# A change to a kernel

A Trainium2 kernel in raw Bass. Each change is traced through the code before it is run; then its result is given, and at the end why.

## The inputs

From the reference program:

~~~python
kernel_name = 'mk_seq_postln_d2_jaxref_r8_3cc907'
~~~

The reference program's inputs, by name, type and shape:

~~~text
L0_attn_x: float32 [4, 512, 128]
L0_attn_w_qkv: float32 [128, 384]
L0_attn_wo: float32 [128, 128]
L0_attn_lambda_q1: float32 [8]
L0_attn_lambda_q2: float32 [8]
L0_attn_lambda_k1: float32 [8]
L0_attn_lambda_k2: float32 [8]
L0_attn_norm_w: float32 [16, 8]
L0_ffn_w_gate: float32 [352, 128]
L0_ffn_w_up: float32 [352, 128]
L0_ffn_w_down: float32 [128, 352]
L1_attn_Wq: float32 [128, 1024]
L1_attn_bq: float32 [1024]
L1_attn_Wk: float32 [128, 256]
L1_attn_bk: float32 [256]
L1_attn_Wv: float32 [128, 256]
L1_attn_bv: float32 [256]
L1_attn_Wo: float32 [1024, 128]
L1_attn_bo: float32 [128]
L1_ffn_Wr: float32 [128, 8]
L1_ffn_br: float32 [8]
L1_ffn_ln_g: float32 [128]
L1_ffn_ln_b: float32 [128]
L1_ffn_W1: float32 [8, 128, 512]
L1_ffn_b1: float32 [8, 512]
L1_ffn_W2: float32 [8, 512, 128]
L1_ffn_b2: float32 [8, 128]
~~~

## The kernel

This version passes the check below. Parts that the changes do not touch are left out, as marked.

~~~python
from contextlib import ExitStack
import concourse.bass as bass
from concourse import mybir
ALU = mybir.AluOpType
ACT = mybir.ActivationFunctionType
AX = mybir.AxisListType.X
F32 = mybir.dt.float32
BF16 = mybir.dt.bfloat16
U32 = mybir.dt.uint32
P = 128
BATCH, T, E = 4, 512, 128
NT = T // P
H0, HD0 = 16, 8
NG = 8
HF = 4
NTERM = 6
Q_PART = (0, 0, 1, 1, 0, 2)
K_PART = (0, 1, 0, 1, 2, 0)
M_ROW = NTERM * 4
# ... lines 20 to 25 left out
PW = 1280
TSTEP, TW = 3 * P, 15 * P
NE, FF1 = 8, 512
LN_EPS = 1e-5
NEG = -1e30
EXPONENT = 0x7F800000
A_LEAD = 13
STEPS = [(s, c) for s in range(-4, 19) for c in range(4)]
def steps(r):
    return STEPS if r < 1 else [(s, c) for s, c in STEPS if s >= -1]
# ... lines 36 to 38 left out
def max_rows_at(s, c):
    return ((s + 1) // 2,) if c == 1 and s % 2 == 1 and -1 <= s <= 13 else ()
MAX_SLOT, ROW_SLOT = {}, {}
# ... lines 42 to 45 left out
        ROW_SLOT[_g] = len(MAX_SLOT) + len(ROW_SLOT)
SLOTS = len(MAX_SLOT) + len(ROW_SLOT)
# ... lines 48 to 55 left out
AV_PARTS = {}
for _m in range(16):
    for _u, _at in enumerate(((_m + 1, 1), (_m + 1, 2), (_m + 1, 3), (_m + 2, 0) if _m % 2 == 0 else (_m + 1, 3))):
# ... lines 59 to 71 stand in the diff
SUM_SCALED = {6: 0, 7: 1, 9: 2, 10: 3}
TURN_LAG, OUT_LAG = 3, 7
V_FIRST, V_END = 5, NV + 4
# ... lines 75 to 83 left out
def banks0(r):
    return {-1: ((0, 1, 5), (2, 3, 6)), 0: ((0, 1, 6), (2, 3, 5))}.get(r, ((0, 1), (2, 3)))
def build(nc, x, w_qkv, wo, lq1, lq2, lk1, lk2, norm_w, w_gate, w_up, w_down,
# ... lines 87 to 92 stand in the diff
            return ctx.enter_context(nc.sbuf_tensor(name, shape, dt))
        def sem(name):
            return ctx.enter_context(nc.semaphore(name))
        cst = sb("cst", [P, P + HF + 1 + NE])
        ident = cst[:, 0:P]
# ... lines 98 to 113 left out
        wo1_sb = sb("wo1_sb", [P, 8, E])
        bqk = sb("bqk", [P, 2, 12])
        bv_sb = sb("bv_sb", [P, NKV * D1])
        bo_sb = sb("bo_sb", [P, E])
# ... lines 118 to 127 stand in the diff
        XP = sb("XP", [P, NT, E])
        ZB = sb("ZB", [P, NT, E])
        ZC = sb("ZC", [P, NT, E])
        xT = sb("xT", [P, T])
        xnT = sb("xnT", [P, T])
# ... lines 133 to 135 left out
        bnB, mvB, stB = sb("bnB", [P, NT, 6]), sb("mvB", [P, NT, 2]), sb("stB", [P, 2, NT])
        bnC, mvC, stC = sb("bnC", [P, NT, 6]), sb("mvC", [P, NT, 2]), sb("stC", [P, 2, NT])
        PROB = sb("PROB", [P, 2 * 4 * PW])
# ... lines 139 to 144 stand in the diff
        masks_in = PROB[:, 7712:8480].rearrange("p (a m n) -> p a m n", a=2, m=3)
        lam_in = PROB[:, 7680:7712].rearrange("p (a n) -> p a n", a=4)
        QREG = sb("QREG", [P, 8 * T])
# ... lines 148 to 150 left out
        hT = QREG[:, 2816:3584].rearrange("p (s c n) -> p s c n", s=2, c=3)
        q_sc = sb("q_sc", [P, 2, 88])
# ... lines 153 to 163 stand in the diff
        rem = RREG[:, 3 * T:5 * T].rearrange("p (c n) -> p c n", c=2)
        qst = sb("qst", [P, NG, T], BF16)
        kst = sb("kst", [P, NG, T], BF16)
# ... lines 167 to 170 left out
        mrow0 = sb("mrow0", [48, P], BF16)
# ... lines 172 to 182 left out
        rt = sb("rt", [P, 5, NT, NE])
        rs1 = sb("rs1", [P, 4, NT])
        ps = ctx.enter_context(nc.psum_tensor("ps", [P, 8, 512], F32))
        first_in, ffn_in, qk_in, weights_in = sem("first_in"), sem("ffn_in"), sem("qk_in"), sem("weights_in")
        setup_act, setup_pe, setup_dve, setup_pool = sem("setup_act"), sem("setup_pe"), sem("setup_dve"), sem("setup_pool")
        act_order, dve_order, pool_order = sem("act_order"), sem("dve_order"), sem("pool_order")
        x_in, xr_in = sem("x_in"), sem("xr_in")
        xn_turned, xnT_ready, proj0 = sem("xn_turned"), sem("xnT_ready"), sem("proj0")
        hi_ready, rem_ready, parts_ready = sem("hi_ready"), sem("rem_ready"), sem("parts_ready")
        parts_out, terms_in, v0_ready = sem("parts_out"), sem("terms_in"), sem("v0_ready")
        slot0_full, slot0_free = sem("slot0_full"), sem("slot0_free")
        parts0_ready, max0_in = sem("parts0_ready"), sem("max0_in")
        s0_ready, exp0_done, av0_done = sem("s0_ready"), sem("exp0_done"), sem("av0_done")
        o0_out, o0_turned, o0_kept = sem("o0_out"), sem("o0_turned"), sem("o0_kept")
        ms_ready, rms_ready, on_ready, y0_ready, att0_sum = (sem("ms_ready"), sem("rms_ready"), sem("on_ready"),
                                                             sem("y0_ready"), sem("att0_sum"))
        varB, stdB, lnB = sem("varB"), sem("stdB"), sem("lnB")
        varC, stdC, lnC = sem("varC"), sem("stdC"), sem("lnC")
        xs_ready, xq_ready, x_turned, xT_ready = sem("xs_ready"), sem("xq_ready"), sem("x_turned"), sem("xT_ready")
        gu_ready, silu_done, hid_done = sem("gu_ready"), sem("silu_done"), sem("hid_done")
        hs_ready, hq_ready, hid_turned, hT_ready = sem("hs_ready"), sem("hq_ready"), sem("hid_turned"), sem("hT_ready")
        down0, ffn_sum = sem("down0"), sem("ffn_sum")
        proj1, v1_ready, rope_ready, qk_ready = sem("proj1"), sem("v1_ready"), sem("rope_ready"), sem("qk_ready")
        a1_ready, max1_done, exp1_done, rcp1_ready = sem("a1_ready"), sem("max1_done"), sem("exp1_done"), sem("rcp1_ready")
        scaled1, scaled1_dve = sem("scaled1"), sem("scaled1_dve")
        turned1, kept1_dve, kept1_act = sem("turned1"), sem("kept1_dve"), sem("kept1_act")
# ... lines 209 to 217 stand in the diff
        def bcast(row, n):
# ... lines 219 to 225 stand in the diff
            for i, w in enumerate((w_gate, w_up)):
                ffn_loads.append((w_in[:, 384 * i:384 * i + 256].rearrange("p (c n) -> p c n", c=2),
                                  w[0:256, :].rearrange("(c p) n -> p c n", p=P)))
                ffn_loads.append((w_in[0:96, 384 * i + 256:384 * i + 384], w[256:FF0, :]))
            for i, v in enumerate((lq1, lk1, lq2, lk2)):
                ffn_loads.append((lam_in[:, i], bcast(v, HD0)))
            ffn_loads.append((nw_sb[:, :], bcast(norm_w, P)))
            qk_loads = [(wq_sb[:, 0], Wq), (wk_in[:, :], Wk)]
            loads = [
                (wo0_sb[:, :], wo), (rope_sb[:, :, :], rope),
                (wv_sb[:, :], Wv), (wo1_sb[:, :, :], Wo.rearrange("(c p) n -> p c n", p=P)),
# ... lines 237 to 248 stand in the diff
            for h in range(2):
                qk_loads.append((bqk[64 * h:64 * h + 64, 0, 8:12], bk_rows))
                for u in range(2):
                    to, of_ = 64 * h + 32 * u, 64 * h + 32 * (1 - u)
                    qk_loads.append((bqk[to:to + 32, 1, 0:8], bq_rows[of_:of_ + 32, :]))
                    qk_loads.append((bqk[to:to + 32, 1, 8:12], bk_rows[32 * (1 - u):32 * (1 - u) + 32, :]))
            def fetch(k):
                if k:
                    sp.wait_ge(xn_turned, k)
                sp.dma_start(ZC[:, :, :], x_rows[k]).then_inc(x_in, 16)
            def fetch_again(k):
                if k:
                    sp.wait_ge(att0_sum, k)
                sp.dma_start(XN[:, :, :], x_rows[k]).then_inc(xr_in, 16)
            def store_parts(k):
                if k:
                    sp.wait_ge(terms_in, 16 * 2 * HF * k)
                for c, part in enumerate((Q_PART, K_PART)):
                    sp.wait_ge(parts_ready, 2 * k + c + 1)
                    for t in range(NTERM):
                        dst = terms_dram[c, t].rearrange("d j g n -> (j g) d n")
                        sp.dma_start(dst, split[:, c, part[t]]).then_inc(parts_out, 16)
                sp.wait_ge(parts_out, 16 * 2 * NTERM * (k + 1))
            def load_terms(k):
                if k:
                    sp.wait_ge(av0_done, 32 * k)
                for c, dst in ((1, kst), (0, qst)):
# ... lines 276 to 287 stand in the diff
            for dst, src in ((cst[:, 0:P], const[:, 0:P]), (cst[:, P:], const[:, 3 * P:]), (wqkv_sb[:, :], w_qkv)):
                sp.dma_start(dst, src).then_inc(first_in, 16)
            fetch(0)
            sp.wait_ge(setup_pool, 2)
            for dst, src in ffn_loads:
                sp.dma_start(dst, src, allow_slow_non_contiguous=True).then_inc(ffn_in, 16)
            for dst, src in qk_loads:
                sp.dma_start(dst, src, allow_slow_non_contiguous=True).then_inc(qk_in, 16)
            n_loads[:] = [len(ffn_loads), len(qk_loads), len(loads)]
            store_parts(0)
            load_terms(0)
            fetch_again(0)
# ... lines 300 to 307 stand in the diff
                    fetch(r + 2)
                    store_parts(r + 2)
                    load_terms(r + 2)
                    fetch_again(r + 2)
            sp.wait_ge(row_out, 16 * BATCH)
        @block.gpsimd
        def _(pool):
            for i in range(2):
                pool.memset(w_in[96:128, 384 * i + 256:384 * i + 384], 0.0).then_inc(setup_pool, 1)
            pool.wait_ge(setup_pool, 2)
            pool.memset(v0[:, :, :, :], 0.0).then_inc(setup_pool, 1)
            pool.memset(kst[:, :, :], 1.0).then_inc(setup_pool, 1)
            pool.memset(eps[:, 0:1], LN_EPS).then_inc(setup_pool, 1)
# ... lines 321 to 327 stand in the diff
                own[0] += 1
            def settle():
                pool.wait_ge(pool_order, own[0])
# ... lines 331 to 340 left out
            def max_parts0(k, g):
                pool.wait_ge(slot0_free, SLOTS * k + MAX_SLOT[16 * g + 15] + 1)
                if g >= 2:
                    pool.wait_ge(slot0_full, SLOTS * k + ROW_SLOT[g - 2] + 1)
                if NG * k + g:
                    pool.wait_ge(parts0_ready, NG * k + g)
                three([mparts0[:, g % 2, 16 * i:16 * i + 16] for i in range(3)], mx0[:, g % 2], mrem0[:, :], parts0_ready)
            def scale_probs(r, v):
                pool.wait_ge(rcp1_ready, NV * r + v + 1)
                w = P * (v % 4 + 1)
                for half in range(1 if v % 4 == 3 else 2):
                    tile = prob1[:, half, P * (v % 4) * (v % 4 + 1) // 2:][:, 0:w]
                    pool.tensor_scalar(tile, tile, rsum1[:, 2 * v + half:2 * v + half + 1], None, ALU.mult).then_inc(scaled1, 1)
            def rope_sum(r, i):
# ... lines 355 to 357 left out
                pool.tensor_tensor(dst, ropeT[:, i % 2, 0], ropeT[:, i % 2, 1], ALU.add).then_inc(qk_ready, 1)
            def quantise(a, c, n, done):
# ... lines 360 to 365 left out
                step(pool.tensor_tensor(a, a, c, ALU.add))
                yield
                settle()
                step(pool.tensor_tensor(a, a, c, ALU.subtract))
                yield
# ... lines 371 to 378 stand in the diff
                for g in range(NG):
                    if k < BATCH:
                        max_parts0(k, g)
                    if hidden and g in (2, 3):
                        if g == 2:
# ... lines 384 to 389 stand in the diff
                        pool.wait_ge(xs_ready, k + 1)
                    next(rounds)
                if nx < BATCH and v in (10, 13):
                    split_next(nx, (v - 10) // 3)
            def attention1(r):
# ... lines 395 to 403 left out
                for v in range(len(SUM_SCALED), V_END):
                    if v < NV:
                        scale_probs(r, v)
                    if v == 10:
                        bow = bo_sb[:, :].rearrange("p (a n) -> p a n", a=1).broadcast_to([P, NT, E])
                        pool.tensor_tensor(X[:, :, :], X[:, :, :], bow, ALU.add).then_inc(bo_added, 1)
# ... lines 410 to 413 left out
            pool.wait_ge(weights_in, 16 * n_loads[2])
# ... lines 415 to 418 left out
        def _(dve):
            own = [0]
            def step(ins):
                ins.then_inc(dve_order, 1)
                own[0] += 1
            def settle():
                dve.wait_ge(dve_order, own[0])
# ... lines 426 to 432 left out
            def setup(ins):
                ins.then_inc(setup_dve, 1)
                n_setup[0] += 1
            def settle_setup():
                dve.wait_ge(setup_dve, n_setup[0])
            def scales(src, a, c, n, step, settle, done=None):
# ... lines 439 to 444 left out
                step(dve.tensor_scalar(r, r, 1.0 - 2.0 ** -24, None, ALU.mult)); settle()
                step(dve.tensor_tensor(blk(a), blk(src), r.rearrange("p (b a) -> p b a", a=1).broadcast_to([P, nb, QB]), ALU.mult)); settle()
                last = dve.tensor_scalar(c.bitcast(U32), a.bitcast(U32), EXPONENT, None, ALU.bitwise_and)
                if done is None:
                    step(last)
# ... lines 450 to 456 stand in the diff
            values_of_next(0, 6)
# ... lines 458 to 463 stand in the diff
            setup(dve.tensor_reduce(lam_s[:, 0:2], lam_w[:, :, :], AX, ALU.add))
            settle_setup()
            lam_at = n_setup[0]
            dve.wait_ge(setup_act, 1)
            setup(dve.scalar_tensor_tensor(lam[:, :], lam_s[:, 2:3], LAMBDA_INIT, lam_s[:, 3:4], ALU.add, ALU.subtract))
# ... lines 469 to 476 left out
            dve.wait_ge(qk_in, 16 * n_loads[1])
# ... lines 478 to 492 left out
            each = lambda t: t.rearrange("p (t a) -> p t a", a=1).broadcast_to([P, NT, NE])
            every = lambda t: t.rearrange("p (a n) -> p a n", a=1).broadcast_to([P, NT, NE])
            tiles = lambda bank: ps[:, bank, :].rearrange("p (t n) -> p t n", t=NT)
# ... lines 496 to 504 left out
            def scale(src, dst, mv, st, std, n, done):
                dve.wait_ge(std, n)
                step(dve.reciprocal(st[:, 1], st[:, 0])); settle()
                for t in range(NT):
                    ins = dve.tensor_scalar(dst[:, t], src[:, t], mv[:, t, 0:1], st[:, 1, t:t + 1], ALU.subtract, ALU.mult)
                    if t < NT - 1:
# ... lines 511 to 517 stand in the diff
                step(dve.tensor_reduce(q_sc[:, 0, at:at + n // QB], blocks(src), AX, ALU.max, apply_absolute_value=True))
            def block_scale(n):
                s, r = q_sc[:, 0, 0:n // QB], q_sc[:, 1, 0:n // QB]
# ... lines 521 to 523 left out
                step(dve.tensor_scalar(r, r, 1.0 - 2.0 ** -24, None, ALU.mult))
            def over_scale(src, a, n, at=0):
                r = q_sc[:, 1, at:at + n // QB].rearrange("p (b a) -> p b a", a=1).broadcast_to([P, n // QB, QB])
# ... lines 527 to 532 stand in the diff
                    dve.wait_ge(xn_turned, min(i + 3, BATCH))
                    dve.wait_ge(bo_added, i + 1)
                    dve.tensor_tensor(ZC[:, :, :], X[:, :, :], tiles(5), ALU.add).then_inc(att1_sum, 1)
                    dve.wait_ge(att1_sum, i + 1)
                    centre(ZC, bnC, mvC, varC)
                if (s, c) == (-1, 3):
                    if i:
# ... lines 540 to 546 stand in the diff
                    dve.wait_ge(logits_ready, i + 1)
                    step(dve.tensor_tensor(L, ps[:, 5, 0:NT * NE].rearrange("p (t n) -> p t n", t=NT), every(br_sb[:, :]), ALU.add)); settle()
                    step(dve.tensor_reduce(top, L, AX, ALU.max)); settle()
                    step(dve.tensor_tensor(IS, L, each(top), ALU.is_equal))
# ... lines 551 to 588 stand in the diff
                    scale(ZC, XP, mvC, stC, stdC, 3 * i + 3, lnC)
            def gated(r, t, bank):
                dve.wait_ge(silu_done, NT * r + t + 1)
                dve.tensor_tensor(hid[:, t], hid[:, t], ps[:, bank + 1, 0:FF0], ALU.mult).then_inc(hid_done, 1)
            def ffn_stream(s, c, r):
# ... lines 594 to 613 left out
                if (s, c) in DOWN_KEEP:
                    t = DOWN_KEEP[s, c]
                    dve.wait_ge(down0, NT * r + t + 1)
                    dve.tensor_tensor(ZB[:, t], XA[:, t], ps[:, 7, 384:512], ALU.add).then_inc(ffn_sum, 1)
# ... lines 618 to 622 left out
            def maxima0(s, c, k):
                max_banks = banks0(k - 1)[1]
                for n in maxima_at(s, c):
                    ga, j, qt = n // 16, n % 4, n % 16 // 4
                    col = 4 * j + qt
                    dve.wait_ge(slot0_full, SLOTS * k + MAX_SLOT[n] + 1)
                    if n % 16 == 0 and NG * k + ga >= 2:
                        dve.wait_ge(parts0_ready, NG * k + ga - 1)
                    dve.tensor_reduce(mx0[:, ga % 2, col:col + 1], ps[:, max_banks[MAX_SLOT[n] % len(max_banks)], :], AX, ALU.max,
                                      negate=True).then_inc(slot0_free, 1)
# ... lines 633 to 637 left out
            def overlap(r):
                k, i = r + 1, r - 1
                for s, c in steps(r):
                    if k < BATCH:
                        maxima0(s, c, k)
                    if 0 <= r < BATCH:
                        ffn_stream(s, c, r)
                    if 0 <= i < BATCH:
                        experts_stream(s, c, i)
                    if k < BATCH and (s, c) in O0_TURN:
                        g = O0_TURN[s, c]
                        dve.wait_ge(o0_turned, NG * k + g + 1)
                        src = ps[:, 7, :].rearrange("p (q j r) -> p q j r", q=NT, j=HF)[:, :, :, 0:HD0 + 1]
                        dve.tensor_copy(oall_g[:, NT * g:NT * g + NT], src).then_inc(o0_kept, 1)
# ... lines 652 to 685 left out
            def input0(k, v):
# ... lines 687 to 703 left out
                rows = lambda t: t.rearrange("p t n -> p (t n)")
# ... lines 705 to 794 left out
            dve.wait_ge(weights_in, 16 * n_loads[2])
# ... lines 796 to 799 left out
        def _(act):
            def turn_next(k, bank=7):
                act.wait_ge(xn_turned, k + 1)
                act.copy(xnT[:, :], ps[:, bank, :]).then_inc(xnT_ready, 1)
# ... lines 804 to 810 left out
            def std_b(n):
                act.wait_ge(varB, n)
                act.activation(stB[:, 0], mvB[:, :, 1], ACT.Sqrt, bias=eps[:, 0:1]).then_inc(stdB, 1)
            def std_c(n):
                act.wait_ge(varC, n)
                act.activation(stC[:, 0], mvC[:, :, 1], ACT.Sqrt, bias=eps[:, 0:1]).then_inc(stdC, 1)
            EX, OG = rt[:, 1], rt[:, 4]
            def experts_stream(s, c, i):
                if (s, c) == (-1, 1):
                    std_c(3 * i + 1)
                if (s, c) == (0, 3):
                    std_c(3 * i + 2)
# ... lines 823 to 833 stand in the diff
                act.wait_ge(gu_ready, NT * r + t + 1)
                act.activation(hid[:, t], ps[:, bank, 0:FF0], ACT.Silu).then_inc(silu_done, 1)
# ... lines 836 to 850 left out
            def overlap(r):
                k, i = r + 1, r - 1
                s0_banks = banks0(r)[0]
                for s, c in steps(r):
                    if k < BATCH:
                        if 0 <= s < 16:
                            if c in (0, 2) and s >= 2:
                                act.wait_ge(av0_done, 32 * k + 2 * (s - 2) + 1 + c // 2)
                            if c == 0 and s == 0 and k >= 2:
                                act.wait_ge(av1_done, 8 * (k - 1))
                            for q in (8 * s + 2 * c, 8 * s + 2 * c + 1):
                                act.wait_ge(s0_ready, 128 * k + q + 1)
                                act.activation(prob0[:, s % 2, q % 4, q % 8 // 4], ps[:, s0_banks[q % len(s0_banks)], :], ACT.Exp,
                                               scale=float(HD0) ** -0.5).then_inc(exp0_done, 1)
                        if (s, c) in O0_OUT:
                            g = O0_OUT[s, c]
                            act.wait_ge(av0_done, 32 * k + 4 * (g + 1))
                            if g >= 4:
                                act.wait_ge(o0_turned, NG * k + g - 3)
                            elif k:
                                act.wait_ge(y0_ready, k)
                            act.copy(osb[:, g % 4], ps[:, 4, :]).then_inc(o0_out, 1)
                    if 0 <= r < BATCH:
                        ffn_stream(s, c, r)
                    if 0 <= i < BATCH:
                        experts_stream(s, c, i)
# ... lines 877 to 941 left out
            act.wait_ge(weights_in, 16 * n_loads[2])
# ... lines 943 to 946 left out
        def _(pe):
            half = lambda i: slice(64 * i, 64 * i + 64)
            def turn_next(k, bank=7):
                pe.wait_ge(x_in, 16 * (k + 1))
                if k:
                    pe.wait_ge(o0_kept, NG * k)
# ... lines 953 to 955 left out
            def project_next(k, c, bank=7):
# ... lines 957 to 960 left out
                pe.matmul(ps[:, bank, :], wqkv_sb[:, c * E:(c + 1) * E], xnT[:, :], start=True, stop=True).then_inc(proj0, 1)
# ... lines 962 to 966 left out
            def transpose_tiles(src, bank, done):
                for t in range(NT):
                    ins = pe.transpose(ps[:, bank, P * t:P * (t + 1)], src[:, t, :], ident)
                ins.then_inc(done, 1)
            def experts_stream(s, c, i):
                if (s, c) == (0, 1):
                    pe.wait_ge(lnC, 3 * i + 1)
                    transpose_tiles(XP, 5, xc_turned)
                if (s, c) == (0, 3):
                    pe.wait_ge(xTC_ready, i + 1)
# ... lines 977 to 1013 stand in the diff
                else:
                    pe.wait_ge(hid_done, NT * r + t)
# ... lines 1016 to 1039 left out
            def scores0(s, c, k):
                max_banks = banks0(k - 1)[1]
                nm = len(max_banks)
                for n in maxima_at(s, c):
                    j, qt, at = n % 4, n % 16 // 4, MAX_SLOT[n]
                    rows = slice(32 * j, 32 * j + M_ROW)
# ... lines 1046 to 1049 left out
                    if at >= nm:
                        pe.wait_ge(slot0_free, SLOTS * k + at - nm + 1)
                    pe.matmul(ps[:, max_banks[at % nm], :], qst[rows, n // 16, P * qt:P * (qt + 1)], kst[rows, n // 16, :],
                              start=True, stop=True).then_inc(slot0_full, 1)
                for g in max_rows_at(s, c):
                    at = ROW_SLOT[g]
                    pe.wait_ge(parts0_ready, NG * k + g + 1)
                    pe.wait_ge(slot0_free, SLOTS * k + at - nm + 1)
                    pe.transpose(ps[:, max_banks[at % nm], :].bitcast(BF16)[0:48, 0:P], mparts0[:, g % 2], identb).then_inc(slot0_full, 1)
            def overlap(r):
# ... lines 1060 to 1062 left out
                for s, c in steps(r):
                    if k < BATCH:
                        if 0 <= s < 16:
# ... lines 1066 to 1068 left out
                            for q in (8 * s + 2 * c, 8 * s + 2 * c + 1):
                                j, kt = q % 4, 2 * (s % 2) + q % 8 // 4
                                rows = slice(32 * j, 32 * j + M_ROW + 3)
# ... lines 1072 to 1245 left out
def shape_constants(np):
    p = np.arange(P)
    const = np.zeros((P, 3 * P + HF + 1 + NE), np.float32)
# ... lines 1249 to 1258 left out
def kernel(**inputs):
# ... lines 1260 to 1265 left out
    const, rope = shape_constants(_np)
    given = [(name, _np.ascontiguousarray(inputs[name])) for name in _INS] + [("const", const), ("rope", rope)]
    for name, a in given:
        arrays[f"in_{name}_dram"] = a
        args.append(nc.dram_tensor(f"in_{name}_dram", a.shape, _mybir.dt.from_np(a.dtype), kind="ExternalInput").ap())
    args.append(nc.dram_tensor("out_0_dram", (BATCH, T, E), F32, kind="ExternalOutput").ap())
# ... lines 1272 to 1274 left out
~~~

## The check

Each version is built for the chip and then run in the instruction-level simulator with its race detector on. The run must end, and the outputs must be finite and agree with the reference within bounds. A version can fail by a data race, a semaphore race, a deadlock, NaN or inf, wrong values, a read of memory that it has not written, or a refusal by the build. The simulator fills memory that was never written with NaN and refuses most reads of bytes that still belong to an earlier tile.

## Change 1, to the kernel above

~~~diff
--- before.py
+++ after.py
@@ -59,13 +59,21 @@
         AV_PARTS.setdefault(_at, []).append((_m, _u))
 O0_TURN = {(10, 2): 0, (11, 2): 1, (12, 0): 2, (12, 2): 3, (13, 0): 4, (14, 0): 5, (15, 3): 6, (17, 3): 7}
 O0_OUT = {(2 * g + 3, 0): g for g in range(NG)}
-UP, OUT, COMBINE = {}, {}, {}
-for _n in range(8 * NE):
-    _at = 11 + 57 * _n // (8 * NE)
-    _table = (UP, OUT)[_n % 8 // 4]
-    _table.setdefault((_at // 4, _at % 4), []).append((_n // 8, _n % 4))
-    if _n % 8 == 7:
-        COMBINE[(_at + 1) // 4, (_at + 1) % 4] = _n // 8
+NBLK = (T + NE * (P - 1)) // P
+WROW = 2 * FF1 + FF1 // P
+WBUFS = 4
+N_POOL_SETUP = 9 + 4 + NBLK + 2 * NE - 1
+GROUPS = [range(g, min(g + 4, NBLK)) for g in range(0, NBLK, 4)]
+def at_step(x):
+    return x // 4, x % 4
+def weights_uses(i, j):
+    b = j % WBUFS
+    return i * len(range(b, NBLK, WBUFS)) + j // WBUFS + 1
+UP = {at_step(25 + 3 * j): j for j in range(NBLK)}
+OUT = {at_step(27 + 3 * j): j for j in range(NBLK)}
+Y_KEEP = {at_step(28 + 3 * g[-1]): n for n, g in enumerate(GROUPS)}
+XS_TURN = {(5, 0): 0, (5, 2): 1, (6, 0): 2}
+XS_KEEP = {(5, 1): 0, (5, 3): 1, (6, 1): 2}
 QK_ORDER = (8, 0, 1, 9, 2, 3, 10, 4, 5, 11, 6, 7)
 NV = 32
 QK_SCORES = {4: 0, 5: 1, 7: 2, 8: 3, 10: 4}
@@ -87,6 +95,9 @@
           Wq, bq, Wk, bk, Wv, bv, Wo, bo, Wr, br, ln_g, ln_b, W1, b1, W2, b2, const, rope, out):
     x_rows = x.rearrange("b (t p) e -> b p t e", p=P)
     out_rows = out.rearrange("b (t p) e -> b p t e", p=P)
+    xs_dram = nc.dram_tensor("xs_sorted", (NBLK * P, E), F32, kind="Internal").ap()
+    ys_dram = nc.dram_tensor("ys_sorted", (NBLK * P, E), F32, kind="Internal").ap()
+    wpack_dram = nc.dram_tensor("expert_w", (NE, P, WROW), F32, kind="Internal").ap()
     terms_dram = nc.dram_tensor("qk_terms", (2, NTERM, 4, HF, NG, T), BF16, kind="Internal").ap()
     with ExitStack() as ctx:
         def sb(name, shape, dt=F32):
@@ -118,10 +129,32 @@
         wr_sb = sb("wr_sb", [P, NE])
         br_sb = sb("br_sb", [P, NE])
         lng = sb("lng", [P, 2])
-        w1_sb = sb("w1_sb", [P, NE, FF1])
-        w2_sb = sb("w2_sb", [P, NE, FF1 // P, E])
-        b1_sb = sb("b1_sb", [P, NE, FF1 // P])
-        b2_sb = sb("b2_sb", [NE, E])
+        tri, ones = sb("tri", [P, P], BF16), sb("ones", [P, P], BF16)
+        one = sb("one", [1, P])
+        tab = sb("tab", [P, 4 + NBLK + NE * NE])
+        full, at_block = tab[:, 0:4], tab[:, 4:4 + NBLK]
+        below = tab[:, 4 + NBLK:].rearrange("p (e f) -> p e f", e=NE)
+        EXREG = sb("EXREG", [P, NE * WROW])
+        w_all = EXREG[:, :].rearrange("p (e n) -> p e n", e=NE)
+        wbuf = EXREG[:, 0:WBUFS * WROW].rearrange("p (b n) -> p b n", b=WBUFS)
+        ex = [WBUFS * WROW]
+        def part_of_ex(n):
+            ex[0] += n
+            return EXREG[:, ex[0] - n:ex[0]]
+        xs = part_of_ex(NBLK * P).rearrange("p (j n) -> p j n", j=NBLK)
+        ys = xs
+        xsT = part_of_ex(NBLK * P)
+        b2buf = part_of_ex(WBUFS * P)
+        over = part_of_ex(4 * NE).rearrange("p (e k) -> p e k", e=NE)
+        nblk, first, last = part_of_ex(NE), part_of_ex(NE), part_of_ex(NE)
+        lower = part_of_ex(NE * NE).rearrange("p (e f) -> p e f", e=NE)
+        ended = part_of_ex(NBLK * NE).rearrange("p (j e) -> p j e", e=NE)
+        ebf = part_of_ex(NBLK)
+        slot = part_of_ex(NT * NE).rearrange("p (t e) -> p t e", t=NT)
+        posf = part_of_ex(NT)
+        ohb = sb("ohb", [P, NT, NE], BF16)
+        pos = sb("pos", [P, NT], U32)
+        eb = sb("eb", [1, NBLK], mybir.dt.int32)
         XN = sb("XN", [P, NT, E])
         XA = sb("XA", [P, NT, E])
         X = sb("X", [P, NT, E])
@@ -139,6 +172,7 @@
         prob0 = PROB[:, 0:2 * HF * 2 * T].rearrange("p (s j k n) -> p s j k n", s=2, j=HF, k=2)
         prob1 = PROB[:, 0:2 * PW].rearrange("p (h n) -> p h n", h=2)
         probT = PROB[:, 2 * PW:2 * PW + 4 * TW].rearrange("p (s h n) -> p s h n", s=2, h=2)
+        tri_in = PROB[:, 8480:8480 + P]
         w_in = PROB[:, 0:1120]
         w_qn = PROB[:, 1120:2240]
         wk_in = PROB[:, 7168:7424]
@@ -153,11 +187,10 @@
         MREG = sb("MREG", [P, 6 * T])
         k1 = MREG[:, 0:4 * T].rearrange("p (g n) -> p g n", g=NKV)
         v1 = MREG[:, 4 * T:6 * T].rearrange("p (t n) -> p t n", t=NT)
-        hE = MREG[:, 0:4 * T].rearrange("p (f n) -> p f n", f=4)
+        hE = MREG[:, 0:2 * T].rearrange("p (s f n) -> p s f n", s=2, f=4)
         hid = MREG[:, 0:1408].rearrange("p (t n) -> p t n", t=NT)
         hl = MREG[:, 0:1408]
-        acc = MREG[:, 4 * T:5 * T].rearrange("p (t n) -> p t n", t=NT)
-        ohT = MREG[0:NE, 5 * T:6 * T]
+        yg = MREG[:, 2 * T:3 * T].rearrange("p (t n) -> p t n", t=NT)
         RREG = sb("RREG", [P, 5 * T])
         ropeT = RREG[:, 0:4 * T].rearrange("p (s u n) -> p s u n", s=2, u=2)
         split = RREG[:, 0:3 * T].bitcast(BF16).rearrange("p (c s n) -> p c s n", c=2, s=3)
@@ -209,9 +242,14 @@
         av1_done, oT_ready = sem("av1_done"), sem("oT_ready")
         y1_ready, att1_sum, bo_added = sem("y1_ready"), sem("att1_sum"), sem("bo_added")
         xc_turned, xTC_ready, logits_ready, lc_ready = sem("xc_turned"), sem("xTC_ready"), sem("logits_ready"), sem("lc_ready")
-        le_ready, oh_ready, oh_turned, ohT_ready = sem("le_ready"), sem("oh_ready"), sem("oh_turned"), sem("ohT_ready")
-        xe_ready, up_ready, relu_done, down1 = sem("xe_ready"), sem("up_ready"), sem("relu_done"), sem("down1")
-        comb_done, bias2_ready, moe_sum = sem("comb_done"), sem("bias2_ready"), sem("moe_sum")
+        le_ready, oh_ready, rank_ready, eb_ready, pos_ready = (sem("le_ready"), sem("oh_ready"), sem("rank_ready"),
+                                                               sem("eb_ready"), sem("pos_ready"))
+        wpack_out, xs_first, xs_out, xs_in, xsT_ready = (sem("wpack_out"), sem("xs_first"), sem("xs_out"), sem("xs_in"),
+                                                         sem("xsT_ready"))
+        wb_in = [sem(f"wb{b}_in") for b in range(WBUFS)]
+        xs_turned = sem("xs_turned")
+        up_ready, relu_done, down1 = sem("up_ready"), sem("relu_done"), sem("down1")
+        y_kept, ys_out, yg_in, moe_sum = sem("y_kept"), sem("ys_out"), sem("yg_in"), sem("moe_sum")
         row_out = sem("row_out")
         n_loads, lam_ready, quantised = [0, 0, 0], [0], [0]
         block = ctx.enter_context(nc.Block())
@@ -219,7 +257,7 @@
             return bass.AP(tensor=row.tensor, offset=row.offset, ap=[[0, P], [1, n]])
         @block.sync
         def _(sp):
-            ffn_loads = [(w_in[:, 768:1120], w_down)]
+            ffn_loads = [(w_in[:, 768:1120], w_down), (tri_in, const[:, P:2 * P])]
             for half in range(2):
                 for a in range(2):
                     ffn_loads.append((masks_in[64 * half:64 * half + 64, a].rearrange("p m n -> p (m n)"), const[64 * a:64 * a + 64, 0:3 * P]))
@@ -237,12 +275,11 @@
                 (bv_sb[:, :], bcast(bv, NKV * D1)), (bo_sb[:, :], bcast(bo, E)),
                 (wr_sb[:, :], Wr), (br_sb[:, :], bcast(br, NE)),
                 (lng[:, 0:1], ln_g.rearrange("(p a) -> p a", a=1)), (lng[:, 1:2], ln_b.rearrange("(p a) -> p a", a=1)),
-                (w1_sb[:, :, :], W1.rearrange("e d f -> d e f")),
-                (w2_sb[:, :, :, :], W2.rearrange("e (c p) d -> p e c d", p=P)),
-                (b2_sb[:, :], b2),
+                (w_all[:, :, 0:FF1], W1.rearrange("e d f -> d e f")),
             ]
             for c in range(FF1 // P):
-                loads.append((b1_sb[:, :, c], b1.rearrange("e (c p) -> c p e", p=P)[c]))
+                loads.append((w_all[:, :, FF1 + E * c:FF1 + E * (c + 1)], W2.rearrange("e (c p) d -> c p e d", p=P)[c]))
+                loads.append((w_all[:, :, 2 * FF1 + c], b1.rearrange("e (c p) -> c p e", p=P)[c]))
             bq_rows = bq.rearrange("(c p) -> p c", p=P)
             bk_rows = bk.rearrange("(g p) -> p g", p=D1)
             qk_loads.append((bqk[:, 0, 0:8], bq_rows))
@@ -276,12 +313,47 @@
                     for j in range(HF):
                         src = terms_dram[c].rearrange("t d j g n -> j (t d) g n")[j]
                         sp.dma_start(dst[32 * j:32 * j + M_ROW], src).then_inc(terms_in, 16)
-            def max_rows0(k):
-                for g in range(NG):
-                    sp.wait_ge(slot0_free, SLOTS * k + ROW_SLOT[g] + 1)
-                    for i in range(3):
-                        sp.dma_start(qst[M_ROW + i::32, g, :], mrow0[16 * i:16 * i + 16, :]).then_inc(max0_in, 16)
-                    sp.wait_ge(max0_in, 48 * (NG * k + g + 1))
+            def max_rows0(k, g):
+                sp.wait_ge(slot0_free, SLOTS * k + ROW_SLOT[g] + 1)
+                for i in range(3):
+                    sp.dma_start(qst[M_ROW + i::32, g, :], mrow0[16 * i:16 * i + 16, :]).then_inc(max0_in, 16)
+                sp.wait_ge(max0_in, 48 * (NG * k + g + 1))
+            def pack_weights():
+                sp.wait_ge(weights_in, 16 * n_loads[2])
+                sp.dma_start(wpack_dram.rearrange("e p n -> p e n"), w_all).then_inc(wpack_out, 16)
+                sp.dma_start(xs_dram, x.rearrange("b t e -> (b t) e")[0:NBLK * P]).then_inc(xs_first, 16)
+                sp.wait_ge(wpack_out, 16)
+            def fetch_weights(i, j):
+                if j < WBUFS:
+                    sp.wait_ge(eb_ready, i + 1)
+                else:
+                    sp.wait_ge(down1, NBLK * i + j - WBUFS + 1)
+                e = sp.value_load(eb[0:1, j:j + 1], min_val=0, max_val=NE - 1)
+                sp.dma_start(wbuf[:, j % WBUFS], wpack_dram[bass.ds(e, 1)].rearrange("a p n -> p (a n)")).then_inc(wb_in[j % WBUFS], 16)
+                sp.dma_start(b2buf[0:1, P * (j % WBUFS):P * (j % WBUFS + 1)], b2[bass.ds(e, 1), :]).then_inc(wb_in[j % WBUFS], 16)
+            def experts_stream(s, c, i):
+                if (s, c) == (2, 2):
+                    for j in range(WBUFS):
+                        fetch_weights(i, j)
+                if (s, c) == (4, 2):
+                    sp.wait_ge(xs_out, 16 * NT * (i + 1))
+                    for g in GROUPS:
+                        sp.dma_start(xs[:, g[0]:g[-1] + 1], xs_dram[P * g[0]:P * (g[-1] + 1)].rearrange("(j p) n -> p j n", p=P)).then_inc(xs_in, 16)
+                if (s, c) in OUT and OUT[s, c] + WBUFS < NBLK:
+                    fetch_weights(i, OUT[s, c] + WBUFS)
+                if (s, c) in Y_KEEP:
+                    n = Y_KEEP[s, c]
+                    g = GROUPS[n]
+                    sp.wait_ge(y_kept, len(GROUPS) * i + n + 1)
+                    sp.dma_start(ys_dram[P * g[0]:P * (g[-1] + 1)].rearrange("(j p) n -> p j n", p=P), ys[:, g[0]:g[-1] + 1]).then_inc(ys_out, 16)
+            def overlap(r):
+                k, i = r + 1, r - 1
+                for s, c in steps(r):
+                    if k < BATCH:
+                        for g in max_rows_at(s, c):
+                            max_rows0(k, g)
+                    if 0 <= i < BATCH:
+                        experts_stream(s, c, i)
             def give_out(i):
                 sp.wait_ge(lnC, 3 * (i + 1))
                 sp.dma_start(out_rows[i], XP[:, :, :]).then_inc(row_out, 16)
@@ -300,8 +372,9 @@
             for dst, src in loads:
                 sp.dma_start(dst, src, allow_slow_non_contiguous=True).then_inc(weights_in, 16)
             for r in range(-1, BATCH + 1):
-                if r + 1 < BATCH:
-                    max_rows0(r + 1)
+                overlap(r)
+                if r < 0:
+                    pack_weights()
                 if 1 <= r:
                     give_out(r - 1)
                 if r + 2 < BATCH:
@@ -321,7 +394,17 @@
             pool.memset(eps[:, 1:2], RMS_EPS).then_inc(setup_pool, 1)
             pool.wait_ge(setup_pool, 6)
             pool.memset(v0[:, :, :, HD0:HD0 + 1], 1.0).then_inc(setup_pool, 1)
-            pool.wait_ge(setup_pool, 7)
+            pool.memset(ones[:, :], 1.0).then_inc(setup_pool, 1)
+            pool.memset(one[:, :], 1.0).then_inc(setup_pool, 1)
+            for n in range(4):
+                pool.memset(full[:, n:n + 1], float(P * n)).then_inc(setup_pool, 1)
+            for n in range(NBLK):
+                pool.memset(at_block[:, n:n + 1], float(n)).then_inc(setup_pool, 1)
+            for e in range(NE):
+                pool.memset(below[:, e, e:], 0.0).then_inc(setup_pool, 1)
+                if e:
+                    pool.memset(below[:, e, 0:e], 1.0).then_inc(setup_pool, 1)
+            pool.wait_ge(setup_pool, N_POOL_SETUP)
             own = [0]
             def step(ins):
                 ins.then_inc(pool_order, 1)
@@ -371,8 +454,19 @@
                 settle()
                 pool.tensor_tensor(blk(a), blk(a), wide(q_sc[:, 0, 0:nb]), ALU.mult).then_inc(done, 1)
                 yield
+            def sort_tokens(i):
+                if i == 0:
+                    pool.wait_ge(xs_first, 16)
+                pool.wait_ge(lnC, 3 * i + 2)
+                pool.wait_ge(pos_ready, i + 1)
+                for t in range(NT):
+                    pool.indirect_dma_start(xs_dram, bass.IndirectOffsetOnAxis(ap=pos[:, t:t + 1], axis=0), ZC[:, t, :], None).then_inc(xs_out, 16)
+            def unsort_tokens(i):
+                pool.wait_ge(ys_out, 16 * len(GROUPS) * (i + 1))
+                for t in range(NT):
+                    pool.indirect_dma_start(yg[:, t, :], None, ys_dram, bass.IndirectOffsetOnAxis(ap=pos[:, t:t + 1], axis=0)).then_inc(yg_in, 16)
             def overlap(r):
-                k = r + 1
+                k, i = r + 1, r - 1
                 hidden = 0 <= r < BATCH
                 if hidden:
                     rounds = quantise(ha, hc, 1408, hq_ready)
@@ -384,6 +478,10 @@
                             pool.wait_ge(hs_ready, r + 1)
                         next(rounds)
                         next(rounds)
+                    if 0 <= i < BATCH and g == 2:
+                        sort_tokens(i)
+                if 0 <= i < BATCH:
+                    unsort_tokens(i)
             def turn(k, nx, v, rounds):
                 if k < BATCH and 25 <= v < 29:
                     if v == 25:
@@ -450,7 +548,7 @@
                     settle()
                 else:
                     last.then_inc(done, 1)
-            dve.wait_ge(setup_pool, 7)
+            dve.wait_ge(setup_pool, N_POOL_SETUP)
             dve.wait_ge(first_in, 48)
             rest_of_next(0, 0, 6)
             rest_of_next(0, 1, 7)
@@ -458,6 +556,7 @@
             dve.wait_ge(ffn_in, 16 * n_loads[0])
             setup(dve.tensor_copy(identb, ident))
             setup(dve.tensor_copy(pick[:, :, :, :], masks_in))
+            setup(dve.tensor_scalar(tri[:, :], tri_in, 0.0, None, ALU.is_lt))
             for i in range(2):
                 setup(dve.tensor_tensor(lam_w[:, i], lam_in[:, 2 * i], lam_in[:, 2 * i + 1], ALU.mult))
             settle_setup()
@@ -511,7 +610,7 @@
                         step(ins)
                 ins.then_inc(done, 1)
                 dve.wait_ge(done, n)
-            L, EX, IS, OH, OG = (rt[:, i] for i in range(5))
+            L, EX, IS, OG = (rt[:, i] for i in (0, 1, 2, 4))
             top, se, gate, mw = (rs1[:, i] for i in range(4))
             blocks = lambda t: t.rearrange("p (b q) -> p b q", q=QB)
             def block_max(src, n, at=0):
@@ -527,6 +626,25 @@
                 return dve.tensor_tensor(blocks(a), blocks(src), r, ALU.mult)
             def powers(a, c):
                 return dve.tensor_scalar(c.bitcast(U32), a.bitcast(U32), EXPONENT, None, ALU.bitwise_and)
+            def places(i):
+                count = ps[:, 5, NE * NT:NE * (NT + 1)]
+                rows = lambda t, n: t.rearrange("p (e k) -> p e k", k=1).broadcast_to([P, NE, n])
+                cols = lambda t, n: t.rearrange("p (k e) -> p k e", k=1).broadcast_to([P, n, t.shape[1]])
+                step(dve.tensor_tensor(over, rows(count, 4), cols(full, NE), ALU.is_gt)); settle()
+                step(dve.tensor_reduce(nblk, over, AX, ALU.add)); settle()
+                step(dve.tensor_tensor(lower, below, cols(nblk, NE), ALU.mult)); settle()
+                step(dve.tensor_reduce(first, lower, AX, ALU.add)); settle()
+                step(dve.tensor_tensor(last, first, nblk, ALU.add)); settle()
+                blocks_end = last.rearrange("p (k e) -> p k e", k=1).broadcast_to([P, NBLK, NE])
+                block = at_block.rearrange("p (j k) -> p j k", k=1).broadcast_to([P, NBLK, NE])
+                step(dve.tensor_tensor(ended, blocks_end, block, ALU.is_le)); settle()
+                step(dve.tensor_reduce(ebf, ended, AX, ALU.add)); settle()
+                dve.tensor_scalar(eb[:, :], ebf[0:1, :], float(NE - 1), None, ALU.min).then_inc(eb_ready, 1)
+                before = ps[:, 5, 0:NE * NT].rearrange("p (t e) -> p t e", t=NT)
+                step(dve.scalar_tensor_tensor(slot, cols(first, NT), float(P), before, ALU.mult, ALU.add)); settle()
+                step(dve.tensor_tensor(slot, slot, ohb[:, :, :], ALU.mult)); settle()
+                step(dve.tensor_reduce(posf, slot, AX, ALU.add)); settle()
+                dve.tensor_copy(pos[:, :], posf).then_inc(pos_ready, 1)
             def experts_stream(s, c, i):
                 if (s, c) == (-1, 0):
                     dve.wait_ge(y1_ready, i + 1)
@@ -540,7 +658,7 @@
                         dve.wait_ge(row_out, 16 * i)
                     scale(ZC, XP, mvC, stC, stdC, 3 * i + 1, lnC)
                 if (s, c) == (0, 2):
-                    dve.wait_ge(xc_turned, 2 * i + 1)
+                    dve.wait_ge(xc_turned, i + 1)
                     dve.tensor_copy(xTC[:, :], ps[:, 5, :]).then_inc(xTC_ready, 1)
                     centre(XP, bnC, mvC, varC)
                 if (s, c) == (1, 0):
@@ -551,38 +669,37 @@
                     dve.tensor_tensor(OG, L, each(top), ALU.subtract).then_inc(lc_ready, 1); settle()
                     step(dve.tensor_tensor(IS, IS, every(rank), ALU.mult)); settle()
                     step(dve.tensor_reduce(mw, IS, AX, ALU.max)); settle()
-                    step(dve.tensor_tensor(OH, IS, each(mw), ALU.is_equal)); settle()
+                    dve.tensor_tensor(ohb[:, :, :], IS, each(mw), ALU.is_equal).then_inc(oh_ready, 1)
                 if (s, c) == (1, 2):
                     scale(XP, ZC, mvC, stC, stdC, 3 * i + 2, lnC)
-                if (s, c) == (1, 3):
+                if (s, c) == (2, 0):
+                    dve.wait_ge(rank_ready, i + 1)
+                    if i:
+                        dve.wait_ge(down1, NBLK * i)
+                    places(i)
+                if (s, c) == (2, 3):
                     dve.wait_ge(le_ready, i + 1)
                     step(dve.tensor_reduce(se, EX, AX, ALU.add)); settle()
                     step(dve.reciprocal(gate, se)); settle()
-                    dve.tensor_tensor(OG, OH, each(gate), ALU.mult).then_inc(oh_ready, 1)
-                if (s, c) == (2, 0):
-                    dve.wait_ge(xc_turned, 2 * i + 2)
-                    dve.tensor_scalar(xnT[:, :], ps[:, 5, :], lng[:, 0:1], lng[:, 1:2], ALU.mult, ALU.add).then_inc(xe_ready, 1)
-                if (s, c) == (2, 2):
-                    dve.wait_ge(oh_turned, i + 1)
-                    dve.tensor_copy(ohT, ps[0:NE, 5, :]).then_inc(ohT_ready, 1)
-                    dve.wait_ge(oh_ready, i + 1)
-                if (s, c) in COMBINE:
-                    e = COMBINE[s, c]
-                    dve.wait_ge(down1, NE * i + e + 1)
-                    if e:
-                        dve.wait_ge(comb_done, NT * (NE * i + e))
+                if (s, c) in XS_KEEP:
+                    n = XS_KEEP[s, c]
+                    g = GROUPS[n]
+                    dve.wait_ge(xs_turned, len(GROUPS) * i + n + 1)
+                    dve.tensor_scalar(xsT[:, P * g[0]:P * (g[-1] + 1)], ps[:, 5 + n % 2, 0:P * len(g)], lng[:, 0:1], lng[:, 1:2],
+                                      ALU.mult, ALU.add).then_inc(xsT_ready, 1)
+                if (s, c) in Y_KEEP:
+                    n = Y_KEEP[s, c]
+                    g = GROUPS[n]
+                    dve.wait_ge(down1, NBLK * i + g[-1] + 1)
+                    dve.tensor_copy(ys[:, g[0]:g[-1] + 1], ps[:, 6, 0:P * len(g)].rearrange("p (j n) -> p j n", n=P)).then_inc(y_kept, 1)
+                if (s, c) == (17, 2):
+                    dve.wait_ge(yg_in, 16 * NT * (i + 1))
                     for t in range(NT):
-                        src, g = ps[:, 6, t * P:(t + 1) * P], OG[:, t, e:e + 1]
-                        if e == 0:
-                            ins = dve.tensor_scalar(acc[:, t], src, g, None, ALU.mult)
-                        else:
-                            ins = dve.scalar_tensor_tensor(acc[:, t], src, g, acc[:, t], ALU.mult, ALU.add)
-                        ins.then_inc(comb_done, 1)
-                if (s, c) == (17, 2):
-                    dve.wait_ge(bias2_ready, i + 1)
-                    dve.wait_ge(comb_done, NT * NE * (i + 1))
-                    step(dve.tensor_tensor(ZC[:, :, :], XP[:, :, :], tiles(6), ALU.add)); settle()
-                    dve.tensor_tensor(ZC[:, :, :], ZC[:, :, :], acc, ALU.add).then_inc(moe_sum, 1)
+                        ins = dve.scalar_tensor_tensor(ZC[:, t], yg[:, t], gate[:, t:t + 1], XP[:, t], ALU.mult, ALU.add)
+                        if t < NT - 1:
+                            step(ins)
+                    ins.then_inc(moe_sum, 1)
+                    settle()
                     dve.wait_ge(moe_sum, i + 1)
                     centre(ZC, bnC, mvC, varC)
                 if (s, c) == (18, 0):
@@ -823,11 +940,14 @@
                 if (s, c) == (1, 1):
                     act.wait_ge(lc_ready, i + 1)
                     act.activation(EX, OG, ACT.Exp).then_inc(le_ready, 1)
-                for e, f in UP.get((s, c), ()):
-                    act.wait_ge(up_ready, 32 * i + 4 * e + f + 1)
-                    if NE * i + e:
-                        act.wait_ge(down1, NE * i + e)
-                    act.activation(hE[:, f], ps[:, 5 + f % 2, :], ACT.Relu, bias=b1_sb[:, e, f:f + 1]).then_inc(relu_done, 1)
+                if (s, c) in UP:
+                    j = UP[s, c]
+                    act.wait_ge(up_ready, NBLK * i + j + 1)
+                    if NBLK * i + j >= 2:
+                        act.wait_ge(down1, NBLK * i + j - 1)
+                    for f in range(4):
+                        act.activation(hE[:, j % 2, f], ps[:, 5, P * f:P * (f + 1)], ACT.Relu,
+                                       bias=wbuf[:, j % WBUFS, 2 * FF1 + f:2 * FF1 + f + 1]).then_inc(relu_done, 1)
                 if (s, c) == (17, 3):
                     std_c(3 * i + 3)
             def silu(r, t, bank):
@@ -977,37 +1097,47 @@
                     for t in range(NT):
                         ins = pe.matmul(ps[:, 5, NE * t:NE * (t + 1)], xTC[:, P * t:P * (t + 1)], wr_sb[:, :], start=True, stop=True)
                     ins.then_inc(logits_ready, 1)
-                if (s, c) == (1, 3):
-                    pe.wait_ge(lnC, 3 * i + 2)
-                    pe.wait_ge(lc_ready, i + 1)
-                    transpose_tiles(ZC, 5, xc_turned)
-                if (s, c) == (2, 1):
+                if (s, c) == (1, 2):
                     pe.wait_ge(oh_ready, i + 1)
-                    pe.wait_ge(xe_ready, i + 1)
                     for t in range(NT):
-                        ins = pe.transpose(ps[0:NE, 5, P * t:P * (t + 1)], rt[:, 4, t], ident)
-                    ins.then_inc(oh_turned, 1)
-                for e, f in UP.get((s, c), ()):
-                    if (e, f) == (0, 0):
-                        pe.wait_ge(ohT_ready, i + 1)
-                    if f == 1 and e:
-                        pe.wait_ge(comb_done, NT * (NE * i + e))
-                    if f >= 2 or e:
-                        pe.wait_ge(relu_done, 32 * i + 4 * e + f - 1)
-                    pe.matmul(ps[:, 5 + f % 2, :], w1_sb[:, e, P * f:P * (f + 1)], xnT[:, :], start=True, stop=True).then_inc(up_ready, 1)
-                for e, t in OUT.get((s, c), ()):
-                    if t == 0:
-                        pe.wait_ge(relu_done, 32 * i + 4 * (e + 1))
+                        for u in range(t):
+                            pe.matmul(ps[:, 5, NE * t:NE * (t + 1)], ones[:, :], ohb[:, u], start=(u == 0), stop=False)
+                        pe.matmul(ps[:, 5, NE * t:NE * (t + 1)], tri[:, :], ohb[:, t], start=(t == 0), stop=True)
+                    for t in range(NT):
+                        ins = pe.matmul(ps[:, 5, NE * NT:NE * (NT + 1)], ones[:, :], ohb[:, t], start=(t == 0), stop=(t == NT - 1))
+                    ins.then_inc(rank_ready, 1)
+                if (s, c) in XS_TURN:
+                    n = XS_TURN[s, c]
+                    if n == 0:
+                        pe.wait_ge(xs_in, 16 * len(GROUPS) * (i + 1))
+                    if n == 2:
+                        pe.wait_ge(xsT_ready, len(GROUPS) * i + 1)
+                    for j in GROUPS[n]:
+                        ins = pe.transpose(ps[:, 5 + n % 2, P * (j % 4):P * (j % 4 + 1)], xs[:, j], ident)
+                    ins.then_inc(xs_turned, 1)
+                if (s, c) in UP:
+                    j = UP[s, c]
+                    b = j % WBUFS
+                    pe.wait_ge(wb_in[b], 32 * weights_uses(i, j))
+                    if j == 0:
+                        pe.wait_ge(xsT_ready, len(GROUPS) * (i + 1))
+                    else:
+                        pe.wait_ge(relu_done, 4 * (NBLK * i + j))
                     for f in range(4):
-                        ins = pe.matmul(ps[:, 6, P * t:P * (t + 1)], hE[:, f, P * t:P * (t + 1)], w2_sb[:, e, f, :],
-                                        start=(f == 0), stop=(f == 3))
-                    if t == NT - 1:
-                        ins.then_inc(down1, 1)
-                if (s, c) == (17, 1):
-                    pe.wait_ge(comb_done, NT * NE * (i + 1))
-                    for t in range(NT):
-                        ins = pe.matmul(ps[:, 6, P * t:P * (t + 1)], ohT[:, P * t:P * (t + 1)], b2_sb[:, :], start=True, stop=True)
-                    ins.then_inc(bias2_ready, 1)
+                        ins = pe.matmul(ps[:, 5, P * f:P * (f + 1)], wbuf[:, b, P * f:P * (f + 1)], xsT[:, P * j:P * (j + 1)],
+                                        start=True, stop=True)
+                    ins.then_inc(up_ready, 1)
+                if (s, c) in OUT:
+                    j = OUT[s, c]
+                    b = j % WBUFS
+                    pe.wait_ge(relu_done, 4 * (NBLK * i + j + 1))
+                    if j % 4 == 0 and j:
+                        pe.wait_ge(y_kept, len(GROUPS) * i + j // 4)
+                    for f in range(4):
+                        pe.matmul(ps[:, 6, P * (j % 4):P * (j % 4 + 1)], hE[:, j % 2, f], wbuf[:, b, FF1 + E * f:FF1 + E * (f + 1)],
+                                  start=(f == 0), stop=False)
+                    pe.matmul(ps[:, 6, P * (j % 4):P * (j % 4 + 1)], one[:, :], b2buf[0:1, P * b:P * (b + 1)],
+                              start=False, stop=True).then_inc(down1, 1)
             def gate_up(r, t, bank):
                 if t == 0:
                     pe.wait_ge(xT_ready, 2 * r + 1)
~~~

### Trace

1. The hunks, in order.
- Tables: `NBLK` = 1528//128 = 11, `WROW` = 1028, `WBUFS` = 4, `GROUPS` = 0-3, 4-7, 8-10. UP at 25+3j, OUT at 27+3j, Y_KEEP at 37, 49, 58.
- DRAM: `xs_dram`, `ys_dram`, `wpack_dram`.
- SBUF: `EXREG` replaces the expert weights; adds `tri`, `ones`, `one`, `tab`, `ohb`, `pos`, `eb`. `tri_in` lies in PROB.
- MREG: `hE` 0:1024, `yg` 1024:1536. `acc` and `ohT` leave.
- Semaphores: routing, sorting, weight-slot and y semaphores replace those of the dense path.
- SP: loads into `w_all`, packing, weight fetches, `xs` loads, `ys` stores, a stepped overlap.
- Pool: more setup memsets, scatter and gather.
- DVE: `tri`, `places`, XS_KEEP, Y_KEEP, final sum.
- ACT: four Relus per block from bank 5.
- PE: ranks and transposes, up and down matmuls on banks 5 and 6.

2. Sizes. EXREG has 8*1028 = 8224 words. Its parts are 4112 + 1408 + 1408 + 512 + 32 + 24 + 64 + 88 + 11 + 32 + 4 = 7695, inside it. Removed tiles come to 8352 words per partition; the new ones are about 8590, a growth under 1 KiB. The whole total cannot be formed. `tri_in` ends at 8608 of PROB's 10240 and starts after `masks_in` ends.

3. Setup count. Through the second `v0` memset there are 7; `ones` and `one` make 9, `full` 13, `at_block` 24, `below` 8+7 more, 39. `N_POOL_SETUP` = 9+4+11+16-1 = 39. DVE waits for it, and PE first reads `ones` after `oh_ready`, which DVE raises. Closed. The extra `setup_dve` increment comes before `lam_at = n_setup[0]`, which follows it; ACT's wait on that semaphore is left out.

4. Routing arithmetic. Does the sort fit 11 blocks? Each expert takes ceil(count/128) blocks, and the sum is at most 1528/128, so 11. `over` compares the count with 0, 128, 256, 384, which gives that ceiling, up to 4 for 512 tokens. `below[e, f]` is 1 for f<e, so `first` is an exclusive prefix. `ended` counts experts with last <= j, and `min` with 7 bounds `eb`. Each position is 128*first + rank. Rank needs `tri[p,q]` = 1 for p<q; it comes from `is_lt` on the const's second block, whose definition is left out. A causal mask with NEG above the diagonal gives exactly that.

5. PSUM flags for the ranks. Region t>0 starts with u=0 and start=True, which clears bits over the bank, as the Trainium skill's PSUM page says. Are any groups open then? Each region finishes its own sum before the next starts, and the count region comes last. The fp32 sums of 0/1 bf16 values are exact. DVE reads after `rank_ready`. The logits in bank 5 were read and settled before `oh_ready`. The next PE write to bank 5 waits `xs_in`, which follows `pos_ready`. Closed.

6. EXREG at row 0. `places(0)` writes words the packing DMA reads. Is it after that DMA? SP waits `wpack_out` 16 before `store_parts(1)` and `load_terms(1)`. Row 1's scores need those terms, and DVE runs their maxima in overlap 0, before overlap 1. `eb_ready` then orders the fetches into `wbuf`. Closed.

7. Scatter. Pool waits `xs_first`, `lnC` 3i+2 and `pos_ready` i+1. Padding rows hold x rows or older tokens, so are finite. SP waits 64(i+1) on `xs_out` before reading. For i=1, `places` waits `down1` 11, after row 0's `xs` loads landed. The four scatters are unordered among themselves, but positions are unique, so rows differ. Whether the detector takes the exact rows or the whole tensor is not shown.

8. Weight slots. Block j=4 waits `down1` 11i+1, the completion of block 0 in slot 0; j=10 waits 11i+7, block 6 in slot 2. For b=0, i=1, j=0, `weights_uses` is 3+0+1 = 4, value 128: three row-0 fetches plus one, 32 each. For b=3 it is 2+1 = 3, and row 0 used 3 and 7. Can a later fetch fill an early wait? It is issued only after `down1`, which follows the earlier wait. ACT's bias read finished before `relu_done`, which the down matmul awaited. Each register load of `eb` precedes its DMA, and DVE rewrites `eb` only after `down1` 11i. Closed.

9. `hE` across rows. Row i ends with j=10 in slot 0 and row i+1 starts in slot 0. ACT waits only `down1` 11(i+1)-1, one short of block 10. Is that a race? `up_ready` for the new row follows `xs_in`, `xs_out`, `pos_ready` and DVE's wait for `down1` 11(i+1). Another chain closes it. Within a row, j=2 waits 11i+1, block 0, correct.

10. Banks 5 and 6. Transposes n=0 in 5, n=1 in 6; n=2 waits one `xsT_ready` before writing 5. UP 0 waits all three. UP j waits 4(11i+j) Relus, so PE and ACT never share bank 5. OUT 4 waits the first `y_kept`, OUT 8 the second; Y_KEEP waits 4, 8, 11 blocks. Each down region finishes with the K=1 bias matmul before another start clears the bank. At r>=1 `banks0` leaves 5 and 6 free, and the old bank 6 use began at step 11, earlier than the new 22. Closed for the printed users.

11. `xs`/`ys` share bytes. DVE writes `ys` group 0 after block 3's output, and all transposes were complete at UP 0. Next row's `xs` load follows a scatter that Pool issues after its `ys_out` wait of 48(i+1). Closed. `yg` sits in words that old `hE` occupied; DVE reads it before the overlap ends.

12. Deadlock walk. SP at (2,2) waits `eb_ready`; DVE (2,0) needs PE (1,2), which needs DVE (1,0). SP (4,2) needs Pool after g=2; that needs the group-2 maxima, and PE transposes group 2 at (3,1). PE blocks on `xs_in` only at (5,0). With a hidden row, Pool also waits `hs_ready` at g=2; its step on DVE is left out, yet the old PE already needed group 3's parts at (5,1) behind it. SP (6,3) waits PE's OUT 0 at (6,3). SP (9,1) serves the row of g=5 and then waits `y_kept` from DVE (9,1), fed by OUT 3 at (9,0). SP (14,2) feeds Pool's gather, awaited at (17,2). No cycle appears.

13. Final values. `W2` and `b2` give y, and `scalar_tensor_tensor` forms y*gate + XP, the same sum as before. `gate` is settled at (2,3). ZC is rewritten at (17,2) long after the scatter's reads were waited for. `xc_turned` now rises once a row, and its wait is i+1.

14. Weighing. No printed line yields a fault. The riskiest access is the reused `hE` slot at a row change, closed by `dve.wait_ge(down1, NBLK * i)`. What remains open is treatment of the parallel scatters, the omitted const block, left-out waits on `setup_dve` and the step of `hs_ready`. The forecast is a pass.

Verdict before the run: it passes the check (chance of passing: 77 in 100).

### Result

The version passed the check.

## Why change 1 passed

A near version deadlocked:

~~~text
DeadlockException: Deadlock detected!
simulate(): machine quiescent with 57 timeline(s) still parked — deadlock:
  core 0 I-13165: parked on SemWait { wait: SyncWait { sync_type: semaphore, id: 175, ant_name: Some("xTC_ready"), wait_mode: sem_ge_imm, wait_value: Some(2), wait_reg: None }, receive_overhead_ns: 29 }
  core 0 I-1932: parked on SemWait { wait: SyncWait { sync_type: semaphore, id: 123, ant_name: Some("slot0_free"), wait_mode: sem_ge_imm, wait_value: Some(458), wait_reg: None }, receive_overhead_ns: 8 }
[cut]
~~~

From that version to this one:

~~~diff
--- before.py
+++ after.py
@@ -659,5 +659,5 @@
                     scale(ZC, XP, mvC, stC, stdC, 3 * i + 1, lnC)
                 if (s, c) == (0, 2):
-                    dve.wait_ge(xc_turned, 2 * i + 1)
+                    dve.wait_ge(xc_turned, i + 1)
                     dve.tensor_copy(xTC[:, :], ps[:, 5, :]).then_inc(xTC_ready, 1)
                     centre(XP, bnC, mvC, varC)
~~~

The easiest place to break was the count of `xc_turned`. Before the change PE raised it twice a row: at (0, 1) with `transpose_tiles(XP, 5, xc_turned)` and at (1, 3) with the transpose of `ZC`. DVE waited for `2 * i + 1`, then `2 * i + 2`. The sorted design removes the (1, 3) transpose, so only one increment a row is left. The passing line is `dve.wait_ge(xc_turned, i + 1)`: 1, 2, 3, 4 for the four rows.

The near version kept `2 * i + 1`. Row 0 needs 1 and gets it. Row 1 needs 3, but PE has raised only 2. DVE stops before `tensor_copy(xTC...)`, so `xTC_ready` stays at 1. PE stops at `pe.wait_ge(xTC_ready, i + 1)`, which for i = 1 is the message's wait value 2. PE never reaches the next row's increment. With DVE stopped, its later `maxima0` reductions do not free slots, which likely accounts for the parked `slot0_free` wait of 458.

The rule comes from the code: a cumulative wait must not exceed the increments reachable before it. The message confirms the stall. In the kernel before the change the second transpose protected the same wait.

The trace in hindsight. The forecast was right. Step 13 decided it: "`xc_turned` now rises once a row, and its wait is i+1". It is brief and sits under final values, but it is the exact count the near version gets wrong. Step 12's deadlock walk did not recount this semaphore. Steps 4, 10 and 12 rested partly on left-out lines: the const block behind `tri`, other users of the banks, and the DVE step of `hs_ready`. The result settles those doubts, and that of the parallel scatters, for the simulator only; nothing was run on a chip.

To carry over. When a change removes one of several increments that a semaphore receives per row, recount every remaining cumulative wait on it for the second row as well as the first, since row 0 can pass with the old multiplier.
